# A change to a kernel

A Trainium2 kernel in raw Bass. Each change is traced through the code before it is run; then its result is given, and at the end why.

## The inputs

The reference program's inputs, by name, type and shape:

~~~text
x: float32 [4, 512, 256]
ctx_1024: float32 [4, 1024, 256]
mask_1x1xSxS2_ik0: int32 [1, 1, 512, 1024]
L0_attn_w_qkv: float32 [256, 3072]
L0_attn_w_o: float32 [1024, 256]
L0_attn_log_p: float32 [16, 1, 1]
L0_attn_log_a: float32 [16, 1, 1]
L0_attn_w1: float32 [32, 32]
L0_attn_b1: float32 [32]
L0_attn_w2: float32 [32, 16]
L0_attn_b2: float32 [16]
L0_xattn_Wq: float32 [256, 256]
L0_xattn_Wk: float32 [256, 256]
L0_xattn_Wv: float32 [256, 256]
L0_xattn_Wo: float32 [256, 256]
L0_xattn_bo: float32 [256]
L0_ffn_Wq: float32 [256, 512]
L0_ffn_Wk: float32 [256, 512]
L0_ffn_Ws: float32 [256, 40]
L0_ffn_Wd: float32 [256, 40]
L0_ffn_Wv: float32 [5, 256, 64]
L0_ffn_Wo: float32 [5, 64, 256]
L1_attn_W_qkv: float32 [768, 256]
L1_attn_W_o: float32 [256, 256]
L1_xattn_w_q: float32 [256, 256]
L1_xattn_b_q: float32 [256]
L1_xattn_w_k: float32 [256, 256]
L1_xattn_b_k: float32 [256]
L1_xattn_w_v: float32 [256, 256]
L1_xattn_b_v: float32 [256]
L1_xattn_w_o: float32 [256, 256]
L1_xattn_b_o: float32 [256]
L1_ffn_gate_w: float32 [32, 256]
L1_ffn_gate_bias: float32 [32]
L1_ffn_w_gate: float32 [32, 128, 256]
L1_ffn_w_up: float32 [32, 128, 256]
L1_ffn_w_down: float32 [32, 256, 128]
L1_ffn_sh_gate: float32 [256, 256]
L1_ffn_sh_up: float32 [256, 256]
L1_ffn_sh_down: float32 [256, 256]
~~~

## The kernel

This version passes the check below. Parts that the changes do not touch are left out, as marked.

~~~python
import itertools
import numpy as np
import concourse.bass as bass
from concourse import mybir
from contextlib import ExitStack
F32 = mybir.dt.float32
BF16 = mybir.dt.bfloat16
I32 = mybir.dt.int32
U32 = mybir.dt.uint32
ALU = mybir.AluOpType
ACT = mybir.ActivationFunctionType
AX = mybir.AxisListType
P = 128
B, S, DM = 4, 512, 256
NI = S // P
# ... lines 16 to 44 left out
def clear_all(eng, sems):
# ... lines 46 to 48 left out
    for a, b in zip(firsts, lasts):
        eng.sem_clear(range(a, b + 1))
class Steps:
    def __init__(self, eng, bars, clears):
        self.eng, self.bars, self.clears, self.k = eng, bars, clears, NBARS - 2
    def end(self):
# ... lines 55 to 58 left out
        if self.clears:
            self.eng.sem_clear(self.bars[(k - 1) % NBARS])
# ... lines 61 to 113 left out
        order, ends, at = list(tiles[:2 * ns + lead]), [], 2 * ns + lead
# ... lines 115 to 137 left out
TOPK = 8
TOKENS = B * S
ROOM = TOKENS + P
NBLOCK = (TOKENS * TOPK + NE * (P - 1)) // P
NFULL = -(-((TOKENS - S) * TOPK - NE * (P - 1)) // P)
# ... lines 143 to 145 left out
CB = Attn16("B", CTX, False, False, False, True)
CD = Attn16("D", S, True, False, True, False)
CE = Attn16("E", CTX, False, True, False, True)
CFG = {"B": CB, "D": CD, "E": CE}
# ... lines 150 to 162 left out
EARLY = {"A": [3, 2, 1], "B": [0, 1], "C": [0, 1, 2], "D": [0, 1], "E": [0, 1]}
def decoder(nc, io, out, rounds=B):
    ctx = ExitStack()
    with ctx:
        def sb(name, shape, dt=F32):
            return ctx.enter_context(nc.sbuf_tensor(name, shape, dt))
# ... lines 169 to 205 left out
        slot8 = sb("slot8", [P, NI, TOPK], U32)
# ... lines 207 to 230 left out
        scattered = ctx.enter_context(nc.semaphore("scattered"))
# ... lines 232 to 246 left out
        sm = {}
        for c in CFG:
            if c in STAGES:
                for n in ("proj", "cast", "val", "split", "v_mm", "v_up", "v_zero", "k_ones", *(f"stack_in{gr}" for gr in GROUP_AT.values()), "slot_mm", "slot_free",
                          "m_parts", "m_mm", "m_row", "st_mm", "exp", "pv", "o_up", "recip", "y_mm"):
                    sm[c, n] = sm["B", n] if c == "D" and "B" in STAGES else sem(f"{n}_{c}")
# ... lines 253 to 277 left out
        WIDTH = {"B": 2560, "D": 3584, "E": 2560, "C": 3616}
# ... lines 279 to 290 left out
        def ln_scaled(dve, ch, rows, powered, n, done, to=xn):
# ... lines 292 to 300 left out
        def ln_dve(dve, ch, n, before):
            if before == "A":
# ... lines 303 to 329 left out
        def keep_warm(count, bank=7):
# ... lines 331 to 343 left out
        def a16_sp(sp, c):
            m = M16
            g = lambda n: sm[c.name, n]
# ... lines 347 to 356 left out
        def a16_pool(pool, ch, c):
            vp = M16["VP"][:, 0:c.nj, :, :].rearrange("p j h d -> p (j h) d")
            ch.link(nc.gpsimd.memset(vp[:, :, HD:32], 0.0))
            nc.gpsimd.memset(vp[:, :, HD:HD + 1], 1.0).then_inc(sm[c.name, "v_zero"], 1)
        def a16_pe(pe, c, n):
            m = M16
            g = lambda s: sm[c.name, s]
# ... lines 364 to 543 left out
        def a16_act(act, c, n):
            m = M16
            g = lambda s: sm[c.name, s]
# ... lines 547 to 609 left out
        def a16_dve(dve, ch, c):
            m = M16
            g = lambda s: sm[c.name, s]
# ... lines 613 to 655 left out
            for k, slot in enumerate(c.slots):
# ... lines 657 to 673 left out
                if c.name in x_biased and k == c.tile_slot[NH - 1, c.ns - 1]:
                    bo = boB if c.name == "B" else boE
# ... lines 676 to 683 left out
        def named(prefix, *names):
            if prefix in STAGES:
                for n in names:
                    sm[prefix, n] = sem(f"{n}_{prefix}")
# ... lines 688 to 712 left out
        named("C", "gated", "gl_mm", "sig", "gl_free", "xv_mm", "xv_up", "qk_mm", "qk_up", "s_mm", "negm", "exp", "tr", "pt_up", "v_up", "pv",
# ... lines 714 to 749 left out
        def c_pe(pe, _, n, st):
            m = MC
            g = lambda s: sm["C", s]
# ... lines 753 to 854 left out
        def c_act(act, _, n, st):
            m = MC
            g = lambda s: sm["C", s]
# ... lines 858 to 873 left out
            for s in range(CSTEPS):
                q, i = divmod(s, NI)
                for e in range(2):
                    x = 2 * s + e
                    act.wait_ge(g("negm"), x + 1)
# ... lines 879 to 890 left out
        def mix(ch, part, i, done):
# ... lines 892 to 902 left out
            nc.vector.tensor_tensor(m["V"][:, i, h0 * CW:(h0 + nh) * CW], half[:, 0, :], by[:, 4, :], ALU.add).then_inc(sm["C", "v_up"], 1)
            ch.eng.wait_ge(sm["C", "v_up"], done)
        def c_pool(pool, ch, n, st):
            m = MC
            g = lambda s: sm["C", s]
# ... lines 908 to 913 left out
                    ch.link(nc.gpsimd.tensor_tensor(t, m["at"][:, q % 2, :, :].rearrange("p i (h k) -> p i h k", h=2), pick, ALU.mult))
# ... lines 915 to 920 left out
        def c_dve(dve, ch, n, st):
            m = MC
            g = lambda s: sm["C", s]
# ... lines 924 to 938 left out
            def maximum(s):
                for e in range(2):
                    x = 2 * s + e
                    dve.wait_ge(g("s_mm"), x + 1)
                    nc.vector.tensor_reduce(m["nm"][:, x:x + 1], ps[:, 2 * (s % 2) + e, :], AX.X, ALU.max, negate=True).then_inc(g("negm"), 1)
# ... lines 944 to 952 left out
                return nc.vector.tensor_tensor(m["at"][:, q % 2, i, :].rearrange("p (h k) -> p h k", h=2),
                                               ps[:, 6 + q % 2, i * P:(i + 1) * P].rearrange("p (h k) -> p h k", h=2),
                                               spread(m["rden"][:, i, 2 * q:2 * q + 2], 2, [P, 2, CW]), ALU.mult)
# ... lines 956 to 1053 left out
        def f_pe(pe, _, n, st):
            m = MF
            g = lambda s: sm["F", s]
# ... lines 1057 to 1092 left out
        def f_act(act, _, n, st):
            m = MF
            g = lambda s: sm["F", s]
# ... lines 1096 to 1102 left out
        def f_dve(dve, ch, n, st):
            m = MF
            g = lambda s: sm["F", s]
# ... lines 1106 to 1129 left out
                last = nc.vector.match_replace(m["rp"][:, i, :], m["t8"][:, i, :], m["mb"][:, i, :], -1e30)
            ch.link(last)
            ch.link(nc.vector.tensor_tensor(f2("rp"), f2("rp"), f2("mb"), ALU.is_lt))
            nc.vector.tensor_copy(m["cb"][:, :, :], f2("rp")).then_inc(g("chosen"), 1)
            dve.wait_ge(ahead_x, 16)
            ln_stats(ch, lambda i: M1["x"][:, i, :], next_var)
            ch.link(nc.vector.tensor_tensor(f2("mb"), f2("rp"), f2("sc"), ALU.mult))
            ch.link(nc.vector.tensor_reduce(m["sum"][:, :], f2("mb"), AX.X, ALU.add))
            ch.link(nc.vector.tensor_scalar(m["sum"][:, :], m["sum"][:, :], 1e-20, None, ALU.add))
            ch.link(nc.vector.reciprocal(m["sum"][:, :], m["sum"][:, :]))
            ch.link(nc.vector.tensor_tensor(f2("mb"), f2("mb"), spread(m["sum"][:, :], 2, [P, NI, NE]), ALU.mult))
            ch.link(nc.vector.tensor_scalar(weight, f2("mb"), 2.5, None, ALU.mult))
            ln_scaled(dve, ch, lambda i: M1["x"][:, i, :], next_pow, 0, next_xn, m["xnA"])
            dve.wait_ge(g("down"), NSH)
            for h in range(2):
                rows = x[:, 2 * h:2 * h + 2, :]
                nc.vector.tensor_tensor(rows, rows, ps[:, 6 + h, :].rearrange("p (i c) -> p i c", i=2), ALU.add)
            dve.wait_ge(g("rank_mm"), 1)
            ch.link(nc.vector.tensor_tensor(key, ps[:, 4, 0:NI * NE].rearrange("p (i e) -> p i e", i=NI), spread(taken[:, :], 1, [P, NI, NE]), ALU.add))
            ch.link(nc.vector.tensor_copy(before_last[:, :], taken[:, :]))
            ch.link(nc.vector.tensor_tensor(taken[:, :], taken[:, :], ps[:, 4, NI * NE:(NI + 1) * NE], ALU.add))
            nc.vector.tensor_scalar(ends[:, :], taken[:, :], -1.0, None, ALU.add)
            ch.link(nc.vector.tensor_tensor(key, key, f2("rp"), ALU.mult))
            for i in range(NI):
                last = nc.vector.max(m["p8"][:, i, :], m["key"][:, i, :])
            ch.link(last)
            ch.link(nc.vector.tensor_scalar(slot8[:, :, :], m["p8"][:, :, :], -1.0, None, ALU.add))
        EXTRA["F"] = dict(pe=f_pe, act=f_act, dve=f_dve, pool=lambda pool, *_: next_pool(pool), sp=f_sp)
        def to_slots(pool):
            for i in range(NI):
                for k in range(TOPK):
                    nc.gpsimd.indirect_dma_start(out=slot_rows, out_offset=bass.IndirectOffsetOnAxis(ap=slot8[:, i, k:k + 1], axis=0),
                                                 in_=xn[:, i, :], in_offset=None).then_inc(scattered, 16)
        RX, RT, RH, RY = 9, 3, 3, 24
        NT = B * NI
        AHEAD_T, AHEAD_U = 3, 2
        XSLOTS = NI * DM // ROW
        LATE = (0, 1, 2, 3, 4, 19, 20)
        def g_mem(sb2):
            m = {}
            m["xb"] = sb2("g_xb", [P, RX - XSLOTS, ROW])
            m["xT"] = sb2("g_xT", [P, RT, KD, P])
            m["si"] = sb2("g_si", [P, 2, P])
            m["h"] = sb2("g_h", [P, RH, P])
            m["hT"] = sb2("g_hT", [P, 2, P])
            m["W"] = sb2("g_W", [P, NE, 3 * DM])
            return m
        MG = scope(g_mem)
        MG["sum"] = MG["W"][:, :, :].rearrange("p e c -> p (e c)")[:, 0:NACC * NT * DM].rearrange("p (r t c) -> p r t c", r=NACC, t=NT)
        MG["y"] = wbuf[:, :, :].rearrange("p a c -> p (a c)")[:, 0:RY * DM].rearrange("p (r c) -> p r c", r=RY)
        token = ctxT[:, 0, 0:RY].bitcast(U32)
        scratch = ctxT[:, 1, :]
        x_flat = x[:, :, :].rearrange("p i d -> p (i d)")
        moe_signals = ("tables", "late_in", *(f"x_in{r}" for r in range(RX)), "xt_mm", "xt_up", "gu_mm", "silu", "hid", "ht_mm", "ht_up", "y_mm", "y_up",
                       *(f"added{r}" for r in range(NACC)), *(f"sums_in{q}" for q in range(B)), "summed", "stored")
        sm.update({("G", signal): s for signal, s in zip(moe_signals, [s for (stage, _), s in list(sm.items()) if stage in "CE"])})
        def x_block(b):
            r = b % RX
            return x_flat[:, r * ROW:(r + 1) * ROW] if r < XSLOTS else MG["xb"][:, r - XSLOTS, :]
        def x_rows(b):
            return sums[0][0:TOKENS, :].rearrange("(b t p) d -> p b t d", p=P, t=NI)[:, bass.ds(b, 1), :, :].rearrange("p o t d -> p (o t) d")
        def load_experts(sp, group):
            for e in group:
                sp.dma_start(MG["W"][:, e, :], io["wF"][NSH + e]).then_inc(sm["G", "late_in"] if e in LATE else experts_in, 16)
        def zero_sums(sp):
            sp.dma_start(sums[0][TOKENS:ROOM, :], io["nil"][TOKENS:ROOM, :]).then_inc(zeroed, 16)
            for r in range(1, NACC):
                sp.dma_start(sums[r], io["nil"]).then_inc(zeroed, 16)
        def pad_experts(sp):
            sp.dma_start(slot_rows[NE * ROOM:NE * ROOM + P, :], io["padrows"][0:P, :]).then_inc(padded, 16)
            for e in range(NE):
                end = sp.value_load(ends[0:1, e:e + 1], min_val=ROOM * e, max_val=ROOM * e + TOKENS - S)
                sp.dma_start(slot_rows[bass.ds(end, GROWN), :], io["padrows"]).then_inc(padded, 16)
        def g_sp(sp):
            g = lambda s: sm["G", s]
            m = MG
            load_experts(sp, LATE)
            sp.wait_ge(padded, 16 * (NE + 1))
            sp.wait_ge(x_stored, 16)
            sp.wait_ge(g("tables"), 1)
# ... lines 1210 to 1216 stand in the diff
                sp.dma_start(x_block(b), by_block[bass.ds(at, 1), :, :].rearrange("o p d -> p (o d)")).then_inc(g(f"x_in{b % RX}"), 16)
            for r in range(NACC):
                sp.wait_ge(g(f"added{r}"), 16 * len(range(r, NBLOCK, NACC)))
            for q in range(B):
                for r in range(NACC):
                    sp.dma_start(m["sum"][:, r, NI * q:NI * (q + 1), :], sums[r][S * q:S * (q + 1), :].rearrange("(t p) d -> p t d", p=P)).then_inc(g(f"sums_in{q}"), 16)
            for q in range(B):
                sp.wait_ge(g("summed"), q + 1)
                sp.dma_start(out[q].rearrange("(t p) d -> p t d", p=P), m["sum"][:, 0, NI * q:NI * (q + 1), :]).then_inc(g("stored"), 16)
            sp.wait_ge(g("stored"), 16 * B)
        def g_pool(pool):
            g = lambda s: sm["G", s]
            pool.wait_ge(x_stored, 16)
            pool.wait_ge(zeroed, 16 * NACC)
            for b in range(NBLOCK):
                pool.wait_ge(g("y_up"), b + 1)
                if b >= NACC:
                    pool.wait_ge(g(f"added{b % NACC}"), 16 * (b // NACC))
                nc.gpsimd.indirect_dma_start(out=sums[b % NACC], out_offset=bass.IndirectOffsetOnAxis(ap=token[:, b % RY:b % RY + 1], axis=0),
                                             in_=MG["y"][:, b % RY, :], in_offset=None, compute_op=ALU.add).then_inc(g(f"added{b % NACC}"), 16)
        def g_pe(pe):
            g = lambda s: sm["G", s]
            m = MG
            def turn_x(b):
                pe.wait_ge(g(f"x_in{b % RX}"), 16 * (b // RX + 1))
                if b >= 2:
                    pe.wait_ge(g("xt_up"), b - 1)
                for k in range(KD):
                    last = nc.tensor.transpose(ps[:, b % 2, k * P:(k + 1) * P], x_block(b)[:, k * P:(k + 1) * P], ident[:, :])
                last.then_inc(g("xt_mm"), 1)
            def up(b, e):
                pe.wait_ge(g("xt_up"), b + 1)
                if b >= 2:
                    pe.wait_ge(g("hid"), b - 1)
                for k in range(KD):
                    last = nc.tensor.matmul(ps[:, 2 + b % 2, 0:2 * P], m["xT"][:, b % RT, k, :],
                                            m["W"][:, bass.ds(e, 1), 2 * P * k:2 * P * (k + 1)].rearrange("p o c -> p (o c)"),
                                            start=(k == 0), stop=(k == KD - 1))
                last.then_inc(g("gu_mm"), 1)
            def turn_h(b):
                pe.wait_ge(g("hid"), b + 1)
                if b >= 2:
                    pe.wait_ge(g("ht_up"), b - 1)
                nc.tensor.transpose(ps[:, 4 + b % 2, 0:P], m["h"][:, b % RH, :], ident[:, :]).then_inc(g("ht_mm"), 1)
            def down(b, e):
                pe.wait_ge(g("ht_up"), b + 1)
                if b >= 2:
                    pe.wait_ge(g("y_up"), b - 1)
                nc.tensor.matmul(ps[:, 6 + b % 2, 0:DM], m["hT"][:, b % 2, :], m["W"][:, bass.ds(e, 1), 2 * DM:3 * DM].rearrange("p o c -> p (o c)"),
                                 start=True, stop=True).then_inc(g("y_mm"), 1)
            def expert_of(b):
                return pe.value_load(table[b % P:b % P + 1, 0, b // P:b // P + 1], min_val=0, max_val=NE - 1)
            keep_warm(WARM_BLOCKS, bank=0)
            pe.wait_ge(experts_in, 16 * (NE - len(LATE)))
            pe.wait_ge(g("late_in"), 16 * len(LATE))
            pe.wait_ge(g("tables"), 1)
            expert = {0: expert_of(0)}
            for b in range(-AHEAD_T, NBLOCK):
                t, u = b + AHEAD_T, b + AHEAD_U
                if t < NBLOCK:
                    turn_x(t)
                if b >= 0:
                    turn_h(b)
                if 0 <= u < NBLOCK:
                    up(u, expert[u])
                    if u + 1 < NBLOCK:
                        expert[u + 1] = expert_of(u + 1)
                if b >= 0:
                    down(b, expert.pop(b))
        def g_act(act):
            g = lambda s: sm["G", s]
            m = MG
            for b in range(-AHEAD_T, NBLOCK):
                t, u = b + AHEAD_T, b + AHEAD_U
                if t < NBLOCK:
                    act.wait_ge(g("xt_mm"), t + 1)
                    if t >= RT:
                        act.wait_ge(g("gu_mm"), t - RT + 1)
                    nc.scalar.activation(m["xT"][:, t % RT, :, :], ps[:, t % 2, 0:DM].rearrange("p (k c) -> p k c", k=KD), ACT.Copy).then_inc(g("xt_up"), 1)
                if b >= 0:
# ... lines 1297 to 1305 left out
        def g_dve(dve):
            g = lambda s: sm["G", s]
# ... lines 1308 to 1361 left out
            for q in range(B):
# ... lines 1363 to 1379 left out
        named("A", "rope", "qk_mm", "qk_up", "s_mm", "s_up", "v_mm", "v_up", "out0", "out1", "out2", "out3", "fin0", "fin1", "fin2", "fin3", "fin_half", *(f"fin{c}" for c in range(8, 14)),
              "w1", "gelu", "w2", "mixed", "negm", "exp", "prob", "bank_mm", "bank_up")
# ... lines 1382 to 1449 left out
        def a_sp(sp, b, n, st):
            g = lambda s: sm["A", s]
# ... lines 1452 to 1488 left out
        def a_pe(pe, _, n, st):
            g = lambda s: sm["A", s]
# ... lines 1491 to 1636 left out
        def a_act(act, _, n, st):
            g = lambda s: sm["A", s]
# ... lines 1639 to 1652 left out
            def weights(c):
                _, _, R, L = chunk(c)
                act.wait_ge(g("negm"), c + 1)
# ... lines 1656 to 1673 left out
        def a_dve(dve, ch, n, st):
            g = lambda s: sm["A", s]
# ... lines 1676 to 1692 left out
            def refined(k):
# ... lines 1694 to 1707 left out
                if k == LAST[c]:
                    ch.link(last)
                    nm = m["nm"][:, slot, 0:CH_R[i]]
                    nc.vector.tensor_scalar(nm, nm, -1.0, None, ALU.mult).then_inc(g("negm"), 1)
# ... lines 1712 to 1720 left out
            for k in range(NU + 4):
# ... lines 1722 to 1727 left out
                for y in range(BANKS_TO[k], BANKS_TO[k + 1]):
# ... lines 1729 to 1738 left out
                    else:
                        nc.vector.tensor_tensor(x[:, a, :], x[:, a, :], bank[:, 0:DM], ALU.add).then_inc(g("bank_up"), 1)
                        dve.wait_ge(g("bank_up"), y + 1)
                        if a in EARLY["A"]:
                            ch.link(nc.vector.bn_stats(out=st6[:, a, :], in_=x[:, a, :]))
            dve.wait_ge(g("bank_up"), len(A_BANKS))
        EXTRA["A"] = dict(pe=a_pe, act=a_act, dve=a_dve, pool=lambda *_: None, sp=a_sp)
# ... lines 1746 to 1824 left out
            ln_scaled(dve, ch, lambda i: M1["x"][:, i, :], next_pow, 0, next_xn, MF["xnA"])
            dve.wait_ge(mask_in, 16)
            nc.vector.tensor_scalar(mneg[:, :, :], SU["mi"][:, :, :], 0.0, MASKED, ALU.is_equal, ALU.mult).then_inc(setup_dve, 1)
            dve.wait_ge(setup_dve, 1)
            nc.vector.tensor_reduce(SU["mm"][:, :], mneg[:, :, :], AX.X, ALU.max).then_inc(setup_dve, 1)
            dve.wait_ge(setup_dve, 2)
            nc.vector.tensor_scalar(livec[:, :], SU["mm"][:, :], -1.0, None, ALU.is_ge).then_inc(setup_dve, 1)
            dve.wait_ge(setup_dve, 3)
            for i in range(NI):
                nc.vector.tensor_scalar(SU["dg"][:, i * P:(i + 1) * P], ident[:, :], livec[:, i:i + 1], None, ALU.mult).then_inc(setup_dve, 1)
                nc.vector.tensor_scalar(mneg[:, i, :], mneg[:, i, :], livec[:, i:i + 1], None, ALU.mult)
            dve.wait_ge(ker_in, 5 * 16)
            link(nc.vector.tensor_scalar(m["e"][:, :], m["lp"][:, :], -1.0, None, ALU.mult))
            link(nc.vector.tensor_tensor(m["e"][:, :], m["e"][:, :], m["lp"][:, :], ALU.min))
            dve.wait_ge(maskT_in, 16)
            nc.vector.tensor_scalar(mnegT[:, :, :], SU["mt"][:, :, :], 0.0, MASKED, ALU.is_equal, ALU.mult).then_inc(setup_dve, 1)
            dve.wait_ge(kt_act, 2)
            link(nc.vector.tensor_scalar(m["r"][:, :], m["lp"][:, :], 0.0, None, ALU.max))
            link(nc.vector.tensor_tensor(m["r"][:, :], m["r"][:, :], m["la"][:, :], ALU.add))
            link(nc.vector.tensor_scalar(m["e"][:, 0:1], m["r"][:, 0:1], -1.0, None, ALU.mult))
            dve.wait_ge(setup_dve, 4 + NI)
            dve.wait_ge(setup_act, 1)
            for j in range(CTX // P):
                nc.vector.tensor_tensor(mnegT[:, j, :], mnegT[:, j, :], live[:, :], ALU.mult)
            dve.wait_ge(kt_act, 3)
            nc.vector.tensor_scalar(m["kt"][:, :], m["kt"][:, :], m["e"][:, 0:1], None, ALU.mult).then_inc(kt_ready, 1)
            dve.wait_ge(setup_loaded, N_SETUP * 16)
            nc.vector.memset(xn[:, :, DM + 1:ROW], 0.0)
            nc.vector.tensor_copy(xn[:, :, DM], moeC[:, NE + 18:NE + 18 + NI])
            nc.vector.tensor_copy(earlierb[:, :], m["tri"][:, :])
            nc.vector.tensor_copy(taken[:, :], moeC[:, 0:NE])
            dve.wait_ge(kt_ready, 1)
            nc.vector.scalar_tensor_tensor(out=biasA[:, :], in0=m["kt"][:, :], scalar=m["b2"][:, 0:1], in1=m["ahead"][:, :],
                                           op0=ALU.add, op1=ALU.add)
        def setup_pe(pe):
            pe.wait_ge(setup_pool_sem, 11)
            for k in range(KD):
                next_pe(pe, k, k)
            pe.wait_ge(setup_dve, 3 + NI)
            nc.tensor.matmul(ps[:, 2, :], SU["ones"][:, :], SU["dg"][:, :], start=True, stop=True).then_inc(setup_pe_sem, 1)
        def setup_scalar(act):
            m = MK
            setup_act_queue(act)
            for k in range(KD):
                next_act(act, k, k)
            act.wait_ge(setup_pe_sem, 1)
            nc.scalar.activation(live[:, :], ps[:, 2, :], ACT.Copy).then_inc(setup_act, 1)
            act.wait_ge(kt_dve, 2)
            nc.scalar.activation(m["la"][:, :], m["e"][:, :], ACT.Exp).then_inc(kt_act, 1)
            act.wait_ge(kt_act, 1)
            nc.scalar.activation(m["la"][:, :], m["la"][:, :], ACT.Ln, bias=1.0).then_inc(kt_act, 1)
            act.wait_ge(kt_dve, 4)
            nc.scalar.activation(m["kt"][:, :], m["dist"][:, :], ACT.Ln, bias=1.0, scale=m["r"][:, 1:2]).then_inc(kt_act, 1)
        block = ctx.enter_context(nc.Block())
        def load_weights(sp, s):
            sp.dma_start(W(s, 0, WIDTH[s]), io["w" + s]).then_inc(w_loaded[s], 16)
        @block.sync
        def _(sp):
            st = Steps(sp, bars, True)
            setup_sp(sp)
            st.end()
            st.end_round(counting + [padded, zeroed, experts_in])
            done_by_now = [ctx_loaded, *x_biased.values(), *w_loaded.values(), *(a for (stage, _), a in sm.items() if stage != STAGES[-1])]
            def one_round(b, last):
                load_weights(sp, ORDER[0])
                for n, s in enumerate(STAGES):
                    if s in CFG:
                        a16_sp(sp, CFG[s])
                    elif s == "F":
                        f_sp(sp, b, last)
                    else:
                        EXTRA[s]["sp"](sp, b, n, st)
                    if s in ORDER and ORDER.index(s) + 1 < len(ORDER):
                        load_weights(sp, ORDER[ORDER.index(s) + 1])
                    if last and s == "C":
                        zero_sums(sp)
                    if last and s == "E":
                        pad_experts(sp)
                    if s == STAGES[-1]:
                        clear_all(sp, done_by_now)
# ... lines 1905 to 1910 stand in the diff
                sp.dma_start(x_rows(b), x[:, :, :]).then_inc(x_stored, 16)
            with sp.Fori(0, rounds - 1) as b:
                one_round(b, False)
            one_round(rounds - 1, True)
            g_sp(sp)
        @block.gpsimd
        def _(pool):
            st = Steps(pool, bars, False)
# ... lines 1919 to 1925 stand in the diff
                        ln_pool(pool, n - 1)
                    if s in CFG:
                        a16_pool(pool, ch, CFG[s])
                    else:
# ... lines 1930 to 1936 stand in the diff
            st = Steps(act, bars, False)
            setup_scalar(act)
            st.end()
            st.end_round()
            with act.Fori(0, rounds) as b:
                for n, s in enumerate(STAGES):
                    if s in CFG:
                        a16_act(act, CFG[s], n - 1)
                    else:
                        if n:
                            ln_act(act, n - 1)
                        EXTRA[s]["act"](act, None, n - 1, st)
                    st.end()
                st.end_round()
            g_act(act)
        @block.vector
        def _(dve):
            st = Steps(dve, bars, False)
            setup_vector(dve)
            st.end()
            st.end_round()
            with dve.Fori(0, rounds) as b:
                ch = Chain(dve, dve_chain)
                for n, s in enumerate(STAGES):
                    if n:
                        ln_dve(dve, ch, n - 1, STAGES[n - 1])
                    if s in CFG:
                        a16_dve(dve, ch, CFG[s])
                    else:
                        EXTRA[s]["dve"](dve, ch, n - 1, st)
                    st.end()
                st.end_round()
            g_dve(dve)
        @block.tensor
        def _(pe):
            st = Steps(pe, bars, False)
            setup_pe(pe)
            st.end()
            st.end_round()
            with pe.Fori(0, rounds) as b:
                for n, s in enumerate(STAGES):
                    if s in CFG:
                        a16_pe(pe, CFG[s], n - 1)
                    else:
                        if n:
                            keep_warm(WARM_LN, bank=5)
                            ln_pe(pe, n - 1)
                            keep_warm(WARM_T, bank=5)
                        EXTRA[s]["pe"](pe, None, n - 1, st)
                    if s == STAGES[-1]:
                        keep_warm(WARM_ROUND, bank=0)
                    st.end()
                keep_warm(WARM_CLEAR, bank=0)
                st.end_round()
            g_pe(pe)
def lay_out_more(d, a, ktiles):
    import numpy as np
    wo = a["L0_ffn_Wo"].reshape(320, DM)
    wop = np.zeros((3 * P, DM), wo.dtype)
    wop[:320] = wo
    d["wC"] = np.concatenate([ktiles(w) for w in (a["L0_ffn_Wq"], a["L0_ffn_Wk"],
                                                  np.concatenate([a["L0_ffn_Ws"], a["L0_ffn_Wd"]], 1),
                                                  a["L0_ffn_Wv"].transpose(1, 0, 2).reshape(DM, 320), wop)], 1)
    gate = np.concatenate([a["L1_ffn_sh_gate"].reshape(2, P, DM), a["L1_ffn_w_gate"]])
    up = np.concatenate([a["L1_ffn_sh_up"].reshape(2, P, DM), a["L1_ffn_w_up"]])
    down = np.concatenate([a["L1_ffn_sh_down"].reshape(DM, 2, P).transpose(1, 0, 2), a["L1_ffn_w_down"]])
    def feature_rows(w):
        return w.transpose(0, 2, 1).reshape(-1, KD, P, P).transpose(0, 2, 1, 3).reshape(-1, P, DM)
    d["wF"] = np.concatenate([feature_rows(gate), feature_rows(up), down.transpose(0, 2, 1)], 2)
    halves = d["wF"][2:, :, :2 * DM].reshape(-1, P, 2, KD, P)
    d["wF"][2:, :, :2 * DM] = halves.transpose(0, 1, 3, 2, 4).reshape(-1, P, 2 * DM)
    d["gateW"] = a["L1_ffn_gate_w"].T
    d["gateB"] = a["L1_ffn_gate_bias"]
    perm = np.array([(8 * t + first + h) * HD + f for t in range(2) for first, width in HEAD_GROUPS for f in range(HD) for h in range(width)])
    for stage, blocks in (("wB", 4), ("wD", 8), ("wE", 4)):
        w = d[stage]
        d[stage] = np.concatenate([w[:, :blocks * DM].reshape(P, blocks, DM)[:, :, perm].reshape(P, -1), w[:, blocks * DM:]], 1)
    for n in ("q", "k"):
        d[f"b{n}E"] = a["L1_xattn_b_" + n][perm].reshape(2, P).T
    halves = np.arange(1024).reshape(4, 4, 2, 32).transpose(0, 2, 1, 3).reshape(-1)
# ... lines 2017 to 2070 left out
def kernel(**inputs):
# ... lines 2072 to 2079 left out
    out = nc.dram_tensor("out_0", (B, S, DM), _mybir.dt.float32, kind="ExternalOutput").ap()
    decoder(nc, io, out, B)
    r = _run(nc, [arrays], core_ids=[0])
    return r.results[0]["out_0"]
~~~

## The check

Each version is built for the chip and then run in the instruction-level simulator with its race detector on. The run must end, and the outputs must be finite and agree with the reference within bounds. A version can fail by a data race, a semaphore race, a deadlock, NaN or inf, wrong values, a read of memory that it has not written, or a refusal by the build. The simulator fills memory that was never written with NaN and refuses most reads of bytes that still belong to an earlier tile. The race detector takes semaphore waits and drains, with what follows from them, as order. Queue order serves between TensorE's matmuls and transposes, except in the row-tile case below; on another engine it does not order a compute instruction's write after an earlier compute instruction's read, whatever the distance. It also counts as data races, when nothing orders them, two engines on one PSUM bank and 32-partition quadrant, reads included; two matmuls from different row tiles of one tiling mode into one bank and quadrant; and two Pool instructions in which different Q7 cores both read or both write the same 16 partitions, the cores being counted from each operand's start partition. A wait on an engine's compute instruction covers its earlier compute instructions. Most reads of SBUF or PSUM bytes last written under another tensor's name are refused, padding included.

## Change 1, to the kernel above

~~~diff
--- before.py
+++ after.py
@@ -1210,7 +1210,7 @@
             by_block = slot_rows.rearrange("(a p) d -> a p d", p=P)
             for b in range(NBLOCK):
                 if b == NFULL:
-                    sp.wait_ge(scattered, 16 * B * NI * TOPK)
+                    sp.wait_ge(scattered, 16 * NI * TOPK)
                 if b >= RX:
                     sp.wait_ge(g("y_up"), b - RX + 1)
                 at = sp.value_load(table[b % P:b % P + 1, 1, b // P:b // P + 1], min_val=0, max_val=NE * ROOM // P)
@@ -1905,6 +1905,7 @@
                     st.end()
                     if s == "A":
                         sp.sem_clear(x_stored)
+                        sp.sem_clear(scattered)
                     if s == "B":
                         clear_all(sp, [sem_b for (stage, _), sem_b in sm.items() if stage == "B"])
                 st.end_round([s for s in counting if s not in done_by_now])
@@ -1919,7 +1920,7 @@
             setup_pool(pool)
             st.end()
             st.end_round()
-            with pool.Fori(0, rounds) as b:
+            def one_round():
                 ch = Chain(pool, pool_chain)
                 for n, s in enumerate(STAGES):
                     if n:
@@ -1930,7 +1931,13 @@
                         EXTRA[s]["pool"](pool, ch, n, st)
                     st.end()
                 st.end_round()
+            with pool.Fori(0, rounds - 1) as b:
+                one_round()
+                pool.wait_ge(sm["A", "negm"], 1)
                 to_slots(pool)
+                pool.wait_ge(scattered, 16 * NI * TOPK)
+            one_round()
+            to_slots(pool)
             g_pool(pool)
         @block.scalar
         def _(act):
~~~

### Trace

1. The hunks in order.
 - `g_sp`: the wait on `scattered` before block `NFULL` drops from 16·B·NI·TOPK = 16·4·4·8 = 2048 to 16·4·8 = 512.
 - Sync block: `sp.sem_clear(scattered)` is added after the barrier of stage A, in both traces of SP's `one_round`.
 - Pool block: the `Fori(0, rounds)` body becomes a function `one_round()` without `to_slots`.
 - Pool block: three looped rounds each end with a wait on `sm["A", "negm"]`, `to_slots` and a wait for 512. A fourth round follows outside the loop, with `to_slots` and then `g_pool`. Buffers involved are `xn`, `slot8` and DRAM `slot_rows`.

2. Count of `scattered`. `to_slots` issues NI·TOPK = 4·8 = 32 DMAs with `.then_inc(scattered, 16)`, thus 512 per call. Round 0: SP clears a zero value after A, and Pool's first call takes it to 512 during round 1's stage A. SP clears after A of round 1, the second call again gives 512, and so on. The third call runs during round 3's A. SP's unrolled last round clears it once more, and the call after the loop brings 512. The value `sp.wait_ge(scattered, 16 * NI * TOPK)` is therefore reached exactly.

3. Can the clear overtake increments or a wait? In trip 1 Pool executes `pool.wait_ge(scattered, 16 * NI * TOPK)` before it enters the next `one_round()` and so before its `st.end()` of A. SP clears only after its own `st.end()` for A. The body of `end` is left out; SP's existing `sp.sem_clear(x_stored)` and the clear of an older bar rest on it as a meeting of the engines. All 32 DMAs have posted their full 16 by then, as the Trainium skill's DMA page asks: only the full increment means that all data landed. The next increments follow Pool's `st.end_round()`, later than SP's clear. The clear is ordered on both sides.

4. Could SP's final wait be met by the third call's 512? SP passes the last round's A barrier and clears in its own program order, long before `g_sp(sp)`. The only increments after that are the last call's 32. No stale count survives.

5. Blocks below `NFULL` read `slot_rows` without waiting for `scattered`. Are the first three rounds' rows complete then? Pool waited for each 512 before joining the following A barrier, and SP reaches `g_sp` after the barriers of the last round. Those rows have landed. The last round's rows are guarded by the wait at `NFULL` as before.

6. The new wait on `negm`. Can an old value satisfy it? `done_by_now` takes every `sm` entry whose stage is not `STAGES[-1]`, and A is not the last stage because `to_slots` follows F's results. SP runs `clear_all(sp, done_by_now)` before `st.end()` of the last stage, and Pool waits after `st.end_round()`. So the value is 0 until DVE's `.then_inc(g("negm"), 1)` in the new A. The next clear stands in the following last stage, behind several barriers that Pool also joins. The aliases made by `sm.update` draw only from stages C and E, so A's `negm` has no second user.

7. Does DVE's first `negm` need Pool? `EXTRA["A"]` gives `pool=lambda *_: None`, so Pool produces nothing in A, and its only duty there is the barrier at A's end. Pool's wait precedes that barrier, while the printed `negm` increment precedes DVE's own arrival. No cycle appears in printed lines; parts of `a_dve` and `a_pe` are left out. Trips 0, 1 and 2 of the loop are followed by rounds 1, 2 and 3, so each wait has an A to meet. After the unrolled last round there is no wait on `negm`, which would otherwise hang.

8. Do the later reads meet a rewrite? `to_slots` reads `xn` and `slot8`, now during A of the next round. F writes its lookahead into `m["xnA"]`, while `ln_scaled` defaults to `to=xn` for normalisations after A. `slot8` is written by F's final `tensor_scalar`. Pool's completion wait lies before the A barrier, so both rewrites come after the DMAs have ended. That adds order. Whether an unseen line of A touches `xn` is not visible; the old scatter was already in flight in that stage.

9. Tracing Pool's round twice: is the barrier index right? `Steps` keeps `k` in Python, and SP already traces its `one_round` twice with `Fori(0, rounds - 1)` followed by a final call. The looped trace must return `k` to its start for each trip, so the second trace begins alike. `Chain(pool, pool_chain)` is made anew per round, as the old body did. Rounds total 3 + 1 = 4 on Pool, as on SP and the other engines.

10. Operands. `sem_clear(scattered)` has the form of `sem_clear(x_stored)`. The indirect DMA stays on Pool, which the Trainium skill's DMA page names for indirect transfers.

11. The riskiest new access is the reset of `scattered`, closed by Pool's wait for 512 before the A barrier. The wait on `negm` is closed by the clear in the last stage. No fault was found; the remaining doubt is a hidden wait on the old cumulative count. The forecast is a pass.

Verdict before the run: it passes the check (chance of passing: 83 in 100).

### Result

The version failed with a semaphore race.

~~~text
SemaphoreRace: Pool (I-3847) drains, which waits for semaphore $114 scattered to reach 1024, the software DGE's count for the DMAs it queued on it, but the semaphore is at 512 after being decremented or cleared without a dma_reset: on hardware Pool is still waiting (dma_reset the semaphore before clearing it).
~~~

## Trying a fix

The message says that Pool drains and needs `scattered` at 1024 for the DMAs it queued, while the semaphore stands at 512. Each `to_slots` call adds 4·8·16 = 512. The first call reaches 512 in round 1's A; the added `sp.sem_clear(scattered)` zeroes it after that stage. The second call, in round 2's A, brings it only to 512, but the software DGE's running count is 2·512 = 1024. The clear sets this off; Pool's wait for 512 orders it but does not reset that count. A repair needs a count that never falls. So the clear goes, the wait at `NFULL` returns to 4·512 = 2048, and the looped wait for 512, met for good after trip 0, goes too. The drain is likely in `st.end()`. No other printed clear names `scattered`.

~~~diff
--- before.py
+++ after.py
@@ -1211,5 +1211,5 @@
             for b in range(NBLOCK):
                 if b == NFULL:
-                    sp.wait_ge(scattered, 16 * NI * TOPK)
+                    sp.wait_ge(scattered, 16 * B * NI * TOPK)
                 if b >= RX:
                     sp.wait_ge(g("y_up"), b - RX + 1)
@@ -1906,5 +1906,4 @@
                     if s == "A":
                         sp.sem_clear(x_stored)
-                        sp.sem_clear(scattered)
                     if s == "B":
                         clear_all(sp, [sem_b for (stage, _), sem_b in sm.items() if stage == "B"])
@@ -1936,5 +1935,4 @@
                 pool.wait_ge(sm["A", "negm"], 1)
                 to_slots(pool)
-                pool.wait_ge(scattered, 16 * NI * TOPK)
             one_round()
             to_slots(pool)
~~~

Semaphore and software count now climb together through 512, 1024, 1536 and 2048, so no drain finds them apart. The deferred scatter after `negm` and the separate last round stay. Rewrites of `xn` and `slot8`, and early block reads, again rest on Pool's drain before A's barrier, as in the passing kernel. The risks are that this drain stands elsewhere, or that the clear hid a later fault in the twice-traced round. Both seem small, so a pass is likely. Chance of passing: 86 in 100.

The patched version passed the check.

The run confirms that the patch cures the fault on `scattered`; the patched version was not run on a chip. It keeps the deferred scatter, but gives up the per-round count and Pool's explicit wait for the scatter's end. "A repair needs a count that never falls" is false: the message also allows a `dma_reset` before the clear. That Pool's drain stands before A's barrier is a guess at left-out lines.

## Why change 1 failed

The deciding rule comes from the message: a Pool drain that waits for DMAs queued on a semaphore waits for it to reach the software DGE's total for it, and a clear without a `dma_reset` leaves that total standing. Before the change no printed line cleared `scattered` between rounds, so both grew from 0 alike. The message says that on hardware Pool is still waiting, which is a hang; harm on a chip rests on that statement.

The trace in hindsight. Step 3 fell short. "The clear is ordered on both sides" holds for the visible waits and increments, but the step tested the clear only against those and assumed that a semaphore's value is all the state there is.

Step 10's "`sem_clear(scattered)` has the form of `sem_clear(x_stored)`" is true of the form, but it does not make the clear safe, because the producers differ. `x_stored` is incremented by `sp.dma_start`, a hardware-DGE DMA; `scattered` by `nc.gpsimd.indirect_dma_start`, through the software DGE.

The printed sign was the cumulative wait `16 * B * NI * TOPK` in the passing kernel: `scattered` was let grow over all four rounds with no printed clear in the round loop. The added clear comes without a `dma_reset`, though only a reader who knows the drain's rule can conclude from that.

Step 2's sums are right for the semaphore, and step 4's "No stale count survives" is likewise true of the semaphore only: the software DGE's total survives each clear. In step 11, "closed by Pool's wait for 512" and "No fault was found" fall with step 3. Its remaining doubt, "a hidden wait on the old cumulative count", pointed the right way, for the drain is such a wait, but it was given too little weight.

To carry over. When a change clears a semaphore that Pool-issued DMAs increment, compare the semaphore's value with the software DGE's running total at the next Pool drain: without a `dma_reset`, a clear that follows such DMAs parts them, however well it is ordered.
